# A change to a kernel

A Trainium2 kernel in raw Bass. Each change is traced through the code before it is run; then its result is given, and at the end why.

## The inputs

From the reference program:

~~~python
kernel_name = 'mk_flamingo_gated_d1_seqx_r4_f6b77b'
~~~

The reference program's inputs, by name, type and shape:

~~~text
x: float32 [8, 256, 512]
ctx_2048: float32 [8, 256, 512]
mask_SxS2_bc0: bool [256, 256]
mask_BxS2_bk0: bool [8, 256]
g_xattn: float32 [1]
g_ffn: float32 [1]
L0_xattn_Wq: float32 [512, 512]
L0_xattn_bq: float32 [512]
L0_xattn_Wk: float32 [128, 512]
L0_xattn_bk: float32 [128]
L0_xattn_Wv: float32 [128, 512]
L0_xattn_bv: float32 [128]
L0_xattn_Wo: float32 [512, 512]
L0_xattn_bo: float32 [512]
L0_ffn_gate: float32 [8, 512]
L0_ffn_expert_bias: float32 [8]
L0_ffn_w1: float32 [8, 256, 512]
L0_ffn_w2: float32 [8, 512, 256]
L0_ffn_w3: float32 [8, 256, 512]
L0_ffn_shared_w1: float32 [256, 512]
L0_ffn_shared_w2: float32 [512, 256]
L0_ffn_shared_w3: float32 [256, 512]
~~~

## The kernel

This version passes the check below. Parts that the changes do not touch are left out, as marked.

~~~python
from contextlib import ExitStack
import concourse.bass as bass
from concourse import mybir
ALU = mybir.AluOpType
ACT = mybir.ActivationFunctionType
AX_X = mybir.AxisListType.X
F32 = mybir.dt.float32
F32R = mybir.dt.float32r
BF16 = mybir.dt.bfloat16
U8 = mybir.dt.uint8
I32 = mybir.dt.int32
P = 128
B = 8
L = 256
D = 512
NT = L // P
DC = D // P
H = 32
HD = D // H
G = 8
R = H // G
CH = 4
E = 8
HID = 256
HC = HID // P
TILES = B * NT
UNITS = 32
LAG = 14
EPS = 1e-5
MASKED = -1e30
FLOOR = 1e25
ROW_PAD, ROW_MAX, STACK = 48, 65, 66
PREP = [(11, "T0"), (12, "T1"), (13, "K"), (14, "Q0"), (17, "Q1"), (20, "Q2"), (22, "Q3"), (25, "V0"), (26, "V1")]
# ... lines 34 to 41 left out
    at = (u, name)
    return b if at in MAXT else b - 1 if at in TAIL else b - 2 if at in TAIL2 else b + 1
def hold(eng, met, *waits):
    waits = [(s, n) for s, n in waits if not (isinstance(n, int) and n <= 0)]
    if all(isinstance(n, int) for _, n in waits):
        for s, n in waits:
            eng.wait_ge(s, n)
        return
    for _, n in waits:
        if not isinstance(n, int):
            eng.compute_val(n)
    eng.wait_ge(*met)
    for s, n in waits:
        eng.wait_ge(s, n)
def attention_phase(nc, y_d, xb_d, sc_d, gates, ident_b, w13, room, early, x, ctxT, bc_mask, bc_maskT, pad_mask, g_xattn, g_ffn, WqT, bq, WkT, bk, WvT, bv, WoT, bo,
          gateT, expert_bias, w13T, w2T, s1T, s2T, s3T, ident_in):
    probs, c_raw, q_sg = room
    w2, xb, y, sc_in, s_w2, s_tin, s_yw, s_xbw, s_scw = early
    with ExitStack() as ctx:
        def sb(name, shape, dt=F32):
            return ctx.enter_context(nc.sbuf_tensor(name, shape, dt))
        def sem(name):
            return ctx.enter_context(nc.semaphore(name))
# ... lines 65 to 73 left out
        Wk = sb("Wk", [P, DC * P])
        Wv = sb("Wv", [P, DC * P])
        Wo = pair("Wo", DC * D)
        S1 = pair("S1", DC * HID)
        S3 = pair("S3", DC * HID)
        S2 = pair("S2", HC * D)
        Gt = pair("Gt", DC * E)
        qst = sb("qst", [P, CH, 8, L], F32R)
        kst = sb("kst", [P, CH, 2, L], F32R)
        v_st = sb("v_st", [P, NT, G, 32])
        v_tmp = sb("v_tmp", [P, NT, P])
        a_sb = sb("a_sb", [P, 2, 2, L])
        a_dn = sb("a_dn", [P, DC, L])
        a_hi = sb("a_hi", [P, DC, L], F32R)
        a_lo = sb("a_lo", [P, DC, L], F32R)
        den = sb("den", [P, 64])
# ... lines 90 to 97 left out
        g_hi = sb("g_hi", [P, HC, L], F32R)
        g_lo = sb("g_lo", [P, HC, L], F32R)
        mneg = sb("mneg", [P, NT, L], BF16)
        mnegT = sb("mnegT", [P, NT, L], BF16)
        m_u8 = x2[:, 0, :].bitcast(U8)[:, 0:2 * NT * L].rearrange("p (w t k) -> p w t k", w=2, t=NT)
        row0 = x2[:, 0, :].bitcast(U8)[:, 2 * NT * L:2 * NT * L + L]
        unlike = x_bf[:, :, :, :].rearrange("p t c q -> p (t c q)")[:, 0:NT * L].rearrange("p (t k) -> p t k", t=NT)
        pad01 = x2[0:B, 1, 0:L]
        ones_b = sb("ones_b", [P, B], BF16)
        differs = sb("differs", [P, 1], BF16)
        general = sb("general", [B, 1], I32)
        same = sb("same", [B, 1])
        pad_u8 = x2[0:B, 1, L:2 * L].bitcast(U8)[:, 0:L]
        pad_f = g_hi[0:B, 0, :]
        ident = sb("ident", [P, P])
        bv_b = sb("bv_b", [P, P])
        tgbo = sb("tgbo", [P, D])
        bq_c = sb("bq_c", [P, CH])
        bk_c = sb("bk_c", [P, 1])
        eb_b = sb("eb_b", [P, E])
        mx = sb("mx", [P, 2, 65])
# ... lines 119 to 128 left out
        lg = sb("lg", [P, NT, E])
        eg = sb("eg", [P, NT, E])
        sg = sb("sg", [P, NT, E])
        sel = sb("sel", [P, NT, E])
        oh = sb("oh", [P, NT, E])
        cand = sb("cand", [P, NT, E])
        keep = sb("keep", [P, NT, E])
        sc = sb("sc", [P, NT, E])
        m1 = sb("m1", [P, NT])
        down = sb("down", [P, NT, E])
        ps1 = [ctx.enter_context(nc.psum_tensor(f"ps1_{i}", [P, 2, L], F32)) for i in range(2)]
# ... lines 140 to 145 stand in the diff
        s_whi = sem("s_whi")
        s_wlo = sem("s_wlo")
        s_prep = sem("s_prep")
        s_rows = sem("s_rows")
        s_cprep = sem("s_cprep")
        s_same = sem("s_same")
        s_count = sem("s_count")
        s_gate = sem("s_gate")
        s_padw = sem("s_padw")
# ... lines 155 to 157 left out
        s_ln1 = sem("s_ln1")
        s_rs1 = sem("s_rs1")
        s_xn1 = sem("s_xn1")
# ... lines 161 to 167 left out
        s_stk = [sem(f"s_stk{c}") for c in range(CH)]
# ... lines 169 to 193 left out
        s_rt = sem("s_rt")
        s_silu = sem("s_silu")
        s_act = sem("s_act")
        s_ghi = sem("s_ghi")
# ... lines 198 to 214 stand in the diff
            eng.wait_ge(s, n)
        N_PREP, N_0 = len(PREP), len(items(True, True, False, False))
        N_1, N_FULL = len(items(True, True, True, False)), len(items(True, True, True, True))
        N_7, N_8 = len(items(True, False, True, True)), len(items(False, False, True, True))
        assert N_FULL % 2 == 0
        BASE = N_PREP + N_0 + N_1
        def passes(eng, body, prepare):
            prepare(0, {name: k for k, (_, name) in enumerate(PREP)}, 0)
            body(0, True, True, False, False, N_PREP, N_PREP % 2)
            body(1, True, True, True, False, N_PREP + N_0, (N_PREP + N_0) % 2)
            with eng.Fori(2, B - 1) as i:
                body(i, True, True, True, True, i * N_FULL + (BASE - 2 * N_FULL), BASE % 2)
            n = BASE + N_FULL * (B - 3)
            body(B - 1, True, False, True, True, n, n % 2)
            n += N_7
            body(B, False, False, True, True, n, n % 2)
            n += N_8
            body(B + 1, False, False, False, True, n, n % 2)
        def numbered(attn, nxt, prev, old, base):
            order = items(attn, nxt, prev, old)
            idx = {name: base + k for k, (_, name) in enumerate(order)}
            par = {name: k for k, (_, name) in enumerate(order)}
            at = {u: [name for v, name in order if v == u] for u in range(UNITS)}
            return idx, par, at
        block = ctx.enter_context(nc.Block())
        @block.sync
        def _(sp):
            def f(ap):
                return ap.bitcast(F32)
            def load_weights(lot):
                for src, (_, dst) in zip(raws[lot], lots[lot]):
# ... lines 246 to 257 stand in the diff
                ready((s_thi, nb * NT), (s_xhi, nb * NT - 2 * NT))
                sp.dma_start(x_n[:, :, :], x[nb].rearrange("t p d -> p t d")).then_inc(s_x, 16)
            def load_context(nb):
                ready((s_vtmp, nb * NT))
                sp.dma_start(c_raw[:, :, :], ctxT[nb]).then_inc(s_c, 16)
            def store_k(nb, idx):
                ready((s_free, idx["K"] + 1))
# ... lines 265 to 267 left out
            def store_q(nb, c, idx):
                ready((s_free, idx[f"Q{c}"] + 1))
                sp.dma_start(q_d[nb, c, :, 0:2], f(q_sg[:, c % 2])).then_inc(s_qw[c % 2], 16)
                sp.dma_start(q_d[nb, c, :, 2], f(q_sg[:, c % 2, hi])).then_inc(s_qw[c % 2], 16)
            def load_stack(nb, c):
                ready((s_p2, nb * UNITS - UNITS + 8 * c + 8), (s_qw[c % 2], nb * 64 + 32 * (c // 2) + 32),
                      (s_kw, nb * 32 + 32))
                sp.dma_start(f(qst[0:ROW_PAD, c]), q_d[nb, c].rearrange("(s d) w q -> (d w) s q", d=HD))\
                  .then_inc(s_stk[c], 16)
                sp.dma_start(f(kst[0:ROW_PAD + 1, c]),
                             k_d[nb, 2 * c:2 * c + 2].rearrange("s d w q -> (d w) s q")[0:ROW_PAD + 1])\
                  .then_inc(s_stk[c], 16)
            def max_row(b, c, idx):
                ready((s_free, idx[f"MT{c}"] + 1))
                sp.dma_start(f(qst[ROW_MAX:ROW_MAX + 1, c]), f(mrow[:, c % 2, :])).then_inc(s_max, 16)
            def store_a(b, c):
                ready((s_aev, b * G + 2 * c + 2))
                sp.dma_start(a_d[b].rearrange("(w j) r (c q) -> (j r) w c q", w=2, c=CH)[:, :, c, :],
                             a_sb[:, c % 2]).then_inc(s_aw[c % 2], 16)
            def move_sums(b, c):
                ready((s_aev, b * G + 2 * c + 2), (s_rd, b * 2 + c // 2 - 1))
                for w in range(2):
                    row = 32 * c + 16 * w
                    sp.dma_start(den[row:row + 16, :], a_sb[HD:P:32, c % 2, w, :]).then_inc(s_den[c % 2], 16)
            def load_values(b, h):
                for i in range(2):
                    ready((s_aw[i], b * 32 + 16 * h + 16))
                ready((s_ln2, b * LN2))
                sp.dma_start(a_dn[:, 2 * h:2 * h + 2, :].rearrange("p c q -> p (c q)"),
                             a_d[b, :, 0:HD, 2 * L * h:2 * L * h + 2 * L]).then_inc(s_ar[h], 16)
            def store_r(b, h):
                ready((s_rd, b * 2 + h + 1))
                for i in range(2):
                    c = 2 * h + i
                    sp.dma_start(r_d[b, h, :, L * i:L * i + L], rden[32 * c:32 * c + 32, :]).then_inc(s_rw, 16)
            def load_r(b, h):
                ready((s_rw, b * 64 + 32 * h + 32), (s_ln2, b * LN2))
                sp.dma_start(f(a_lo[:, 2 * h:2 * h + 2, :].rearrange("p c q -> p (c q)")),
# ... lines 306 to 311 stand in the diff
                sp.dma_start(xb_d[bass.ds(b * NT, NT)].rearrange("t p n -> p t n"),
                             x_bf[:, :, :, :].rearrange("p t c q -> p t (c q)")).then_inc(s_xbw, 16)
            def store_scores(b):
                ready((s_rt, b * ROUTE + ROUTE))
                sp.dma_start(sc_d[bass.ds(b * NT, NT)].rearrange("t p e -> p t e"), sc[:, :, :]).then_inc(s_scw, 16)
            def store_y(b, t, idx):
                ready((s_free, idx[f"D{t}"] + 1))
                sp.dma_start(y_d[b * NT + t], x2[:, t, :]).then_inc(s_yw, 16)
            def first_tiles():
                for t in range(NT):
# ... lines 322 to 337 stand in the diff
                    if u == 0 and old and not prev:
                        first_tiles()
                    if u == 0 and nxt:
# ... lines 341 to 343 left out
                    if u == 1 and prev:
                        max_row(b - 1, 3, idx)
                    if u == 3 and old:
# ... lines 347 to 352 stand in the diff
                        store_a(b - 1, c)
                    if u == 9 and attn:
                        max_row(b, 0, idx)
# ... lines 356 to 364 left out
                    if u == 14 and attn:
                        load_stack(b, 3)
# ... lines 367 to 374 left out
                    if nxt and u in (15, 18, 21, 23):
                        store_q(b + 1, {15: 0, 18: 1, 21: 2, 23: 3}[u], idx)
                    if nxt and u == 22:
                        load_stack(b + 1, 0)
# ... lines 379 to 383 left out
                    if u == 30 and nxt:
                        load_stack(b + 1, 1)
            passes(sp, body, prepare)
            for s, n in ((s_kw, 32 * B), (s_rw, 64 * B),
                         (s_qw[0], 64 * B), (s_qw[1], 64 * B), (s_aw[0], 32 * B), (s_aw[1], 32 * B)):
                sp.wait_ge(s, n)
# ... lines 390 to 396 stand in the diff
                pool.wait_ge(s_ln1, nb * LN + 4)
                if isinstance(nb, int) and nb == 0:
                    pool.wait_ge(s_prep, 1)
                pool.tensor_tensor(rs1[:, :], ve1[:, :], mhalf[:, :], ALU.pow).then_inc(s_rs1, 1)
            def deviation2(b, t):
                pool.wait_ge(s_ln2, b * LN2 + 3 * t + 3)
                pool.tensor_tensor(rs2[:, t:t + 1], ve2[:, t:t + 1], mhalf[:, 0:1], ALU.pow).then_inc(s_rs2, 1)
            def values(b, c, idx):
                waits = [(s_pv, b * G - G + 2 * c + 2)]
                if idx is not None:
                    waits.append((s_free, idx["V1"] + 1))
                ready(*waits)
                pool.tensor_copy(v_st[:, :, 2 * c:2 * c + 2, 0:HD],
                                 v_tmp[:, :, 32 * c:32 * c + 32].rearrange("p t (g d) -> p t g d", d=HD))\
                    .then_inc(s_vst, 1)
            def normalise(b, h):
                pool.wait_ge(s_rr[h], b * 16 + 16)
                pool.wait_ge(s_ar[h], b * 16 + 16)
                half = a_dn[:, 2 * h:2 * h + 2, :]
                pool.tensor_tensor(half, half, a_lo[:, 2 * h:2 * h + 2, :].bitcast(F32), ALU.mult).then_inc(s_an, 1)
            def low_values(b, h):
                pool.wait_ge(s_ahi, b * 2 + h + 1)
                pool.tensor_tensor(a_lo[:, 2 * h:2 * h + 2, :], a_dn[:, 2 * h:2 * h + 2, :],
                                   a_hi[:, 2 * h:2 * h + 2, :].bitcast(F32), ALU.subtract).then_inc(s_alo, 1)
            def residual_bias(b):
                pool.wait_ge(s_xr, b * 16 + 16)
                if isinstance(b, int) and b == 0:
                    pool.wait_ge(s_cprep, 4)
                pool.tensor_tensor(x2[:, :, :], x2[:, :, :], tgbo[:, :].unsqueeze(1).broadcast_to([P, NT, D]), ALU.add)\
                    .then_inc(s_xrb, 1)
            def body(b, attn, nxt, prev, old, base, par0):
                idx, _, at = numbered(attn, nxt, prev, old, base)
# ... lines 429 to 443 left out
                    values(b + 1, 0, idx)
                if prev:
                    deviation2(b - 1, 0)
# ... lines 447 to 468 stand in the diff
            pool.wait_ge(s_w13, 16 * E)
            pool.wait_ge(s_pv, B * G)
            for e in range(E):
# ... lines 472 to 495 stand in the diff
                    t = int(name[1])
                    act.wait_ge(s_item, n + 1)
                    act.activation(x_hi[:, :, t * P:t * P + P], m[:, :].rearrange("p (c q) -> p c q", c=DC), ACT.Copy)\
                        .then_inc(s_thi, 1)
                elif name == "K":
                    act.wait_ge(s_item, n + 1)
                    wait(act, s_qw[1], b * 64)
                    act.activation(k_sg[:, hi, :], m[:, 0:L], ACT.Identity, bias=bk_c[:, 0:1]).then_inc(s_khi, 1)
                elif name[0] == "Q":
# ... lines 505 to 509 left out
                    act.activation(q_sg[:, c % 2, hi, :], m[:, 0:L], ACT.Identity, bias=bq_c[:, c:c + 1])\
# ... lines 511 to 518 left out
                elif name[0] == "H":
                    h = int(name[1])
                    act.wait_ge(s_item, n + 1)
                    act.activation(s_g[:, h, :], m[:, 0:L], ACT.Tanh, scale=0.5).then_inc(s_silu, 1)
            def exps(b, v):
                act.wait_ge(s_p2, b * UNITS + v + 1)
                wait(act, s_pv, b * G + (v - 8) // 4 + 1)
                act.activation(probs[:, v % 8, :], ps2[v % 2][:, :, :].rearrange("p h q -> p (h q)"), ACT.Exp,
                               scale=HD ** -0.5).then_inc(s_exp, 1)
            def values_out(b, g):
                act.wait_ge(s_pv, b * G + g + 1)
                wait(act, s_aw[(g // 2) % 2], b * 32 + 16 * (g // 4))
# ... lines 531 to 538 stand in the diff
                    for name in at[u]:
                        nb = batch_of(b, u, name)
                        item(name, nb, idx[name], (par0 + par[name]) % 2, idx)
                    if u in (16, 27) and prev:
                        h = u // 27
                        act.wait_ge(s_an, b * 2 - 2 + h + 1)
                        act.activation(a_hi[:, 2 * h:2 * h + 2, :], a_dn[:, 2 * h:2 * h + 2, :], ACT.Copy)\
                            .then_inc(s_ahi, 1)
                    if u == 7 and old:
                        act.wait_ge(s_free, idx["G"] + 1)
                        act.activation(eg[:, :, :], lg[:, :, :], ACT.Exp, scale=-1.0).then_inc(s_eg, 1)
                    if u in (5, 6) and old:
# ... lines 551 to 561 stand in the diff
                    w = v - 6
                    if w % 4 == 0 and (attn if w >= 0 else prev):
                        values_out(b if w >= 0 else b - 1, w % UNITS // 4)
            passes(act, body, prepare)
        @block.vector
        def _(dve):
            def stats1(nb, t):
                if t == 0:
# ... lines 570 to 576 stand in the diff
                    dve.wait_ge(s_ln1, nb * LN + 3)
                    dve.tensor_scalar(ve1[:, :], mv1[:, :, 1], EPS, None, ALU.add).then_inc(s_ln1, 1)
            def norm1(nb, t):
                dve.wait_ge(s_rs1, nb + 1)
                dve.tensor_scalar(x_n[:, t, :], x_n[:, t, :], mv1[:, t, 0:1], rs1[:, t:t + 1],
# ... lines 582 to 606 stand in the diff
                hold(dve, (s_const, 16 * N_CONST), (s_ln2, b * LN2 + 3 * t + 1))
                dve.bn_aggr(mv2[:, t, :], st2[:, t, :]).then_inc(s_ln2, 1)
                dve.wait_ge(s_ln2, b * LN2 + 3 * t + 2)
                dve.tensor_scalar(ve2[:, t:t + 1], mv2[:, t, 1:2], EPS, None, ALU.add).then_inc(s_ln2, 1)
            def norm2(b, t):
                dve.wait_ge(s_rs2, b * NT + t + 1)
                dve.tensor_scalar(x_n[:, t, :], x2[:, t, :], mv2[:, t, 0:1], rs2[:, t:t + 1],
                                  ALU.subtract, ALU.mult).then_inc(s_xn2, 1)
            def route(b, which):
                def best(dst):
                    return [lambda: dve.tensor_reduce(m1[:, :], sel[:, :, :], AX_X, ALU.max),
                            lambda: dve.tensor_tensor(oh[:, :, :], sel[:, :, :], spread(m1), ALU.is_ge),
                            lambda: dve.tensor_tensor(cand[:, :, :], oh[:, :, :], down[:, :, :], ALU.mult),
                            lambda: dve.tensor_reduce(m1[:, :], cand[:, :, :], AX_X, ALU.max),
                            lambda: dve.tensor_tensor(dst[:, :, :], down[:, :, :], spread(m1), ALU.is_equal)]
                def spread(v):
                    return v[:, :].unsqueeze(2).broadcast_to([P, NT, E])
                steps = [lambda: dve.tensor_scalar(eg[:, :, :], eg[:, :, :], 1.0, None, ALU.add),
                         lambda: dve.reciprocal(sg[:, :, :], eg[:, :, :]),
                         lambda: dve.tensor_tensor(sel[:, :, :], sg[:, :, :],
                                                   eb_b[:, :].unsqueeze(1).broadcast_to([P, NT, E]), ALU.add)]
                steps += best(keep)
                steps += [lambda: dve.scalar_tensor_tensor(sel[:, :, :], keep[:, :, :], MASKED, sel[:, :, :],
                                                           ALU.mult, ALU.add)]
                steps += best(oh)
                steps += [lambda: dve.tensor_tensor(keep[:, :, :], keep[:, :, :], oh[:, :, :], ALU.add),
                          lambda: dve.tensor_tensor(sc[:, :, :], keep[:, :, :], sg[:, :, :], ALU.mult)]
# ... lines 634 to 641 left out
            def item(name, b, n, par):
                m = psm[par]
# ... lines 644 to 648 left out
                elif name == "K":
                    dve.wait_ge(s_khi, b + 1)
                    dve.scalar_tensor_tensor(k_sg[:, lo, :], m[:, 0:L], bk_c[:, 0:1], k_sg[:, hi, :].bitcast(F32),
                                             ALU.add, ALU.subtract).then_inc(s_free, 1)
                elif name[0] == "Q":
                    dve.wait_ge(s_qhi, b * CH + k + 1)
                    dve.scalar_tensor_tensor(q_sg[:, k % 2, lo, :], m[:, 0:L], bq_c[:, k:k + 1],
                                             q_sg[:, k % 2, hi, :].bitcast(F32),
                                             ALU.add, ALU.subtract).then_inc(s_free, 1)
                elif name[0] == "V":
                    dve.wait_ge(s_item, n + 1)
                    wait(dve, s_vst, b * CH)
                    dve.tensor_tensor(v_tmp[:, k, :], m[:, 0:P], bv_b[:, :], ALU.add).then_inc(s_free, 1)
                    dve.sem_inc(s_vtmp, 1)
                elif name[:2] == "MT":
                    dve.wait_ge(s_item, n + 1)
                    wait(dve, s_max, b * 64 + 16 * (k - 1))
                    dve.tensor_scalar(mrow[:, k % 2, :], m[0:16, 0:P], -1.0, FLOOR, ALU.mult, ALU.min)\
                        .then_inc(s_free, 1)
                elif name[0] == "W":
                    dve.wait_ge(s_item, n + 1)
                    dve.wait_ge(s_xrb, b + 1)
                    dve.scalar_tensor_tensor(x2[:, k, :], m[:, :], gates[:, 0:1], x2[:, k, :],
                                             ALU.mult, ALU.add).then_inc(s_free, 1)
# ... lines 673 to 676 left out
                elif name[0] == "G":
                    dve.wait_ge(s_item, n + 1)
                    dve.tensor_copy(lg[:, :, :].rearrange("p t e -> p (t e)"), m[:, 0:NT * E]).then_inc(s_free, 1)
                elif name[0] == "H":
                    dve.wait_ge(s_silu, b * HC + k + 1)
                    dve.scalar_tensor_tensor(s_g[:, k, :], s_g[:, k, :], 1.0, m[:, 0:L], ALU.add, ALU.mult)\
                        .then_inc(s_act, 1)
                    dve.wait_ge(s_act, b * HC + k + 1)
                    dve.scalar_tensor_tensor(s_g[:, k, :], m[:, L:2 * L], 0.5, s_g[:, k, :], ALU.mult, ALU.mult)\
                        .then_inc(s_free, 1)
                elif name[0] == "D":
                    dve.wait_ge(s_item, n + 1)
                    dve.scalar_tensor_tensor(x2[:, k, :], m[:, :], gates[:, 1:2], x2[:, k, :],
                                             ALU.mult, ALU.add).then_inc(s_free, 1)
            def split_weight(lot, k):
                dve.wait_ge(s_whi, (N_W[lot - 1] if lot else 0) + k + 1)
# ... lines 693 to 702 stand in the diff
                    if attn:
                        g, w = u // 4, u % 4
                        c = g // 2
                        dve.wait_ge(s_p1, b * UNITS + u + 1)
# ... lines 707 to 714 stand in the diff
                        norm1(b + 1, u - 9)
                    if u in (4, 19) and prev:
                        h = u // 19
                        for i in range(2):
                            dve.wait_ge(s_den[i], b * 64 - 64 + 32 * h + 32)
                        wait(dve, s_rw, b * 64 - 128 + 32 * h + 32)
                        dve.reciprocal(rden[64 * h:64 * h + 64, :], den[64 * h:64 * h + 64, :]).then_inc(s_rd, 1)
                    if u in (6, 7) and old:
                        h = u - 6
                        dve.wait_ge(s_ghi, b * HC - 2 * HC + h + 1)
                        dve.tensor_tensor(g_lo[:, h, :], s_g[:, h, :], g_hi[:, h, :].bitcast(F32), ALU.subtract)\
                            .then_inc(s_glo, 1)
                    for name in at[u]:
                        nb = batch_of(b, u, name)
                        item(name, nb, idx[name], (par0 + par[name]) % 2)
# ... lines 730 to 738 left out
            passes(dve, body, prepare)
        @block.tensor
        def _(pe):
# ... lines 742 to 755 left out
            def item(name, b, n, par, idx):
                m = psm[par]
                wait(pe, s_free, n - 1)
                k = int(name[-1]) if name[-1].isdigit() else 0
                if name[0] in "TX":
                    if name[0] == "T":
                        pe.wait_ge(s_xn1, b * NT + k + 1)
                    else:
                        pe.wait_ge(s_xn2, b * NT + k + 1)
                    for c in range(DC):
                        last = pe.transpose(m[:, c * P:c * P + P], x_n[:, k, c * P:c * P + P], ident[:, :])
                elif name == "K":
                    pe.wait_ge(s_c, b * 16 + 16)
                    last = plain_mm(m[:, 0:L], [Wk[:, c * P:c * P + P] for c in range(DC)], [c_raw[:, c, :] for c in range(DC)])
# ... lines 770 to 772 left out
                elif name[0] == "Q":
                    pe.wait_ge(s_free, idx["T1"] + 1)
                    last = split_mm(m[:, 0:L], cols(Wq, D, k * P, k * P + P), toks(x_hi, x_lo, 0, L))
                elif name[:2] == "MT":
                    pe.wait_ge(s_mx, b * UNITS + 8 * k + 8)
                    last = pe.transpose(m[0:65, 0:P], mx[:, k % 2, :], ident[:, :])
# ... lines 779 to 785 stand in the diff
                    for t in range(NT):
                        last = split_mm(m[:, t * E:t * E + E], toks(x_hi, x_lo, t * P, t * P + P), cols(Gt, E, 0, E))
                elif name[0] == "H":
                    pe.wait_ge(s_free, idx["X1"] + 1)
                    for i, w in enumerate((S1, S3)):
                        last = split_mm(m[:, i * L:i * L + L], cols(w, HID, k * P, k * P + P), toks(x_hi, x_lo, 0, L))
                elif name[0] == "D":
                    pe.wait_ge(s_glo, b * HC + HC)
                    last = split_mm(m[:, :], toks(g_hi, g_lo, k * P, k * P + P, HC), cols(S2, D, 0, D, HC))
                last.then_inc(s_item, 1)
            def pass1(b, u, masked):
# ... lines 797 to 800 left out
                wait(pe, s_mx, b * UNITS + u - 1)
                o = ps1[u % 2]
                for i in range(2):
                    h = R * (g % 2) + 2 * hp + i
                    last = pe.matmul(o[:, i, :], qst[0:ROW_MAX, c, h, t * P:t * P + P], kst[0:ROW_MAX, c, g % 2, :],
                              start=(i == 0 or not masked), stop=not masked)
                if masked:
                    last = pe.matmul(o[:, :, :], ident_b[:, :], mneg[:, t:t + 1, :].broadcast_to([P, 2, L]),
                                     start=False, stop=True)
                last.then_inc(s_p1, 1)
            def pass2(b, v, masked):
                g, w = v // 4, v % 4
                c, hp, kc = g // 2, w // 2, w % 2
                if v % 8 == 0:
                    pe.wait_ge(s_max, (b * CH + c + 1) * 16)
                wait(pe, s_exp, b * UNITS + v - 1)
                h = R * (g % 2) + 2 * hp
                o = ps2[v % 2]
                if masked:
                    pe.matmul(o[:, :, :], ident_b[:, :], mnegT[:, kc:kc + 1, :].broadcast_to([P, 2, L]),
                              start=True, stop=False)
                pe.matmul(o[:, :, :], kst[0:STACK, c, g % 2, kc * P:kc * P + P], qst[0:STACK, c, h:h + 2, :],
                          start=not masked, stop=True).then_inc(s_p2, 1)
            def pv(b, g):
                pe.wait_ge(s_exp, b * UNITS + 4 * g + 4)
                if g % 2 == 0:
                    pe.wait_ge(s_vst, b * CH + g // 2 + 1)
                wait(pe, s_aev, b * G + g - 1)
                o = psa[g % 2]
                for kc in range(NT):
                    for j in range(R):
                        slot = (4 * g + 2 * (j // 2) + kc) % 8
                        last = pe.matmul(o[32 * j:32 * j + 32, 0:L], v_st[:, kc, g, :],
# ... lines 834 to 843 stand in the diff
            def program(masked):
# ... lines 845 to 850 stand in the diff
                            for name in at[u]:
                                if (name[:2] == "MT") == last:
                                    item(name, batch_of(b, u, name), idx[name], (par0 + par[name]) % 2, idx)
                        side(False)
                        v = u - LAG
                        if attn if v >= 0 else prev:
                            pass2(b if v >= 0 else b - 1, v % UNITS, masked)
                        w = v - 5
# ... lines 859 to 870 stand in the diff
LN = 4
LN2 = 6
ROUTE = 16
def expert_phase(nc, y_d, xb_d, sc_d, gates, ident_b, w13, early, out):
    LAG_T, LAG_D = 2, 3
    w2, xb, y, sc, s_w2, s_tin, s_yw, s_xbw, s_scw = early
    with ExitStack() as ctx:
        def sb(name, shape, dt=F32):
            return ctx.enter_context(nc.sbuf_tensor(name, shape, dt))
        def sem(name):
            return ctx.enter_context(nc.semaphore(name))
        up = sb("up", [P, 2, HID])
        hid = sb("hid", [P, 2, HID], BF16)
        hidT = sb("hidT", [P, 2, HC, P], BF16)
        res = sb("res", [P, 2, D])
        ps_h = [ctx.enter_context(nc.psum_tensor(f"ps_h{i}", [P, 2, HID], F32)) for i in range(4)]
        ps_t = [ctx.enter_context(nc.psum_tensor(f"ps_t{i}", [P, HC, P], BF16)) for i in range(2)]
        ps_o = [ctx.enter_context(nc.psum_tensor(f"ps_o{i}", [P, D], F32)) for i in range(2)]
# ... lines 889 to 896 left out
        def wait(eng, s, n):
            if isinstance(n, int) and n <= 0:
                return
            eng.wait_ge(s, n)
        K = 2 * E
        block = ctx.enter_context(nc.Block())
        def passes(eng, body):
            body(0, True, False)
            with eng.Fori(1, TILES // 2) as i:
                body(i, True, True)
            body(TILES // 2, False, True)
        @block.sync
        def _(sp):
            def load(i, t):
                wait(sp, s_up, i * K + t * E - E)
# ... lines 912 to 918 left out
            sp.wait_ge(s_yw, 32 * B)
            sp.wait_ge(s_xbw, 16 * B)
            sp.wait_ge(s_scw, 16 * B)
# ... lines 922 to 931 left out
        def _(pool):
            pool.wait_ge(s_w2, 16 * E)
        @block.tensor
        def _(pe):
            def products(i, k):
# ... lines 937 to 939 left out
                wait(pe, s_hid, i * K + k - 3)
# ... lines 941 to 944 left out
            def turn(i, k):
                pe.wait_ge(s_hid, i * K + k + 1)
                wait(pe, s_hTc, i * K + k - 1)
# ... lines 948 to 950 left out
            def down(i, k):
                t, e = k // E, k % E
                pe.wait_ge(s_hTc, i * K + k + 1)
                if isinstance(i, int) and i == 0 and k == 0:
                    pe.wait_ge(s_w2, 16 * E)
# ... lines 956 to 961 left out
            def body(i, this, last):
# ... lines 963 to 970 left out
        def _(act):
            def body(i, this, last):
                if not this:
                    return
                for k in range(K):
                    t, e = k // E, k % E
                    act.wait_ge(s_up, i * K + k + 1)
                    wait(act, s_hid, i * K + k - 1)
# ... lines 979 to 981 left out
        def _(dve):
            def gated(i, k):
                t, e = k // E, k % E
                dve.wait_ge(s_sl, i * K + k + 1)
                wait(dve, s_hT, i * K + k - 1)
                dve.scalar_tensor_tensor(hid[:, k % 2, :], ps_h[k % 4][:, 1, :], sc[:, t, e:e + 1], up[:, k % 2, :],
                                         ALU.mult, ALU.mult).then_inc(s_hid, 1)
            def turned(i, k):
                dve.wait_ge(s_hT, i * K + k + 1)
                wait(dve, s_dn, i * K + k - 1)
                dve.tensor_copy(hidT[:, k % 2], ps_t[k % 2][:, :, :]).then_inc(s_hTc, 1)
            def result(i, k):
                t = k // E
                dve.wait_ge(s_dn, i * K + k + 1)
                wait(dve, s_out[t], i * 16)
                dve.scalar_tensor_tensor(res[:, t, :], ps_o[t][:, :], gates[:, 1:2], y[:, t, :], ALU.mult, ALU.add)                   .then_inc(s_res, 1)
            def body(i, this, last):
# ... lines 999 to 1007 left out
def build(nc, x, ctxT, bc_mask, bc_maskT, pad_mask, g_xattn, g_ffn, WqT, bq, WkT, bk, WvT, bv, WoT, bo,
# ... lines 1009 to 1012 left out
    with ExitStack() as ctx:
        gates = ctx.enter_context(nc.sbuf_tensor("gates", [P, 2], F32))
        ident_b = ctx.enter_context(nc.sbuf_tensor("ident_b", [P, P], BF16))
        w13 = ctx.enter_context(nc.sbuf_tensor("w13", [P, E, DC, 2 * HID], BF16))
        probs = ctx.enter_context(nc.sbuf_tensor("probs", [P, 8, 2 * L], F32))
        c_raw = ctx.enter_context(nc.sbuf_tensor("c_raw", [P, DC, L], F32))
        q_sg = ctx.enter_context(nc.sbuf_tensor("q_sg", [P, 2, 2, L], F32R))
# ... lines 1020 to 1023 left out
        def sem(name):
            return ctx.enter_context(nc.semaphore(name))
# ... lines 1026 to 1032 left out
def kernel(**inputs):
# ... lines 1034 to 1043 left out
    w13 = np.concatenate([w1, w3], axis=1)
# ... lines 1045 to 1070 left out
~~~

## The check

Each version is built for the chip and then run in the instruction-level simulator with its race detector on. The run must end, and the outputs must be finite and agree with the reference within bounds. A version can fail by a data race, a semaphore race, a deadlock, NaN or inf, wrong values, a read of memory that it has not written, or a refusal by the build. The simulator fills memory that was never written with NaN and refuses most reads of bytes that still belong to an earlier tile.

## Change 1, to the kernel above

~~~diff
--- before.py
+++ after.py
@@ -140,6 +140,8 @@
         ps2 = [ctx.enter_context(nc.psum_tensor(f"ps2_{i}", [P, 2, L], F32)) for i in range(2)]
         psa = [ctx.enter_context(nc.psum_tensor(f"psa_{i}", [P, 512], F32)) for i in range(2)]
         psm = [ctx.enter_context(nc.psum_tensor(f"psm_{i}", [P, 512], F32)) for i in range(2)]
+        s_ident = sem("s_ident")
+        s_mask = sem("s_mask")
         s_const = sem("s_const")
         s_wraw = [sem(f"s_wraw{i}") for i in range(3)]
         s_wkv = sem("s_wkv")
@@ -198,17 +200,16 @@
         s_glo = sem("s_glo")
         s_w13 = sem("s_w13")
         hi, lo = 0, 1
-        N_CONST = 12
-        pr = probs[:, :, :].rearrange("p s n -> p (s n)")
-        def raw(n, slot):
-            return pr[:, slot * 512:slot * 512 + n]
+        N_MASK, N_CONST = 4, 7
+        pr = w13[:, :, :, :].bitcast(F32).rearrange("p e c n -> p (e c n)")
+        def raw(n, col):
+            return pr[:, col:col + n]
         lots = [[(Wq, raw(DC * D, 0))],
-                [(S2, raw(HC * D, 6)), (Gt, den[:, 0:DC * E]), (S1, a_sb[:, :, :, :].rearrange("p a b q -> p (a b q)")),
-                 (S3, a_dn[:, :, :].rearrange("p c q -> p (c q)"))],
-                [(Wo, raw(DC * D, 0))]]
-        raws = [[WqT], [s2T, gateT, s1T, s3T], [WoT]]
-        N_W = [1, 5, 6]
-        SPLIT_AT = {1: (1, 0), 2: (1, 1), 3: (1, 2), 5: (1, 3), 12: (2, 0)}
+                [(Wo, raw(DC * D, 2048))],
+                [(S2, raw(HC * D, 4096)), (Gt, raw(DC * E, 7168)), (S1, raw(DC * HID, 5120)), (S3, raw(DC * HID, 6144))]]
+        raws = [[WqT], [WoT], [s2T, gateT, s1T, s3T]]
+        N_W = [1, 2, 6]
+        SPLIT_AT = {(0, 26): (1, 0), (1, 2): (2, 0), (1, 3): (2, 1), (1, 4): (2, 2), (1, 6): (2, 3)}
         def wait(eng, s, n):
             if isinstance(n, int) and n <= 0:
                 return
@@ -246,12 +247,16 @@
                     sp.dma_start(dst, src).then_inc(s_wraw[lot], 16)
             sp.dma_start(x_n[:, :, :], x[0].rearrange("t p d -> p t d")).then_inc(s_x, 16)
             load_weights(0)
+            sp.dma_start(Wk[:, :], WkT).then_inc(s_wkv, 16)
             sp.dma_start(c_raw[:, :, :], ctxT[0]).then_inc(s_c, 16)
-            sp.dma_start(Wk[:, :], WkT).then_inc(s_wkv, 16)
             sp.dma_start(Wv[:, :], WvT).then_inc(s_wkv, 16)
-            sp.wait_ge(s_cprep, 3)
+            consts = [(bv_b[:, :], bv.partition_broadcast(P)),
+                      (gates[:, 0:1], g_xattn.partition_broadcast(P)), (gates[:, 1:2], g_ffn.partition_broadcast(P)),
+                      (tgbo[:, :], bo.partition_broadcast(P)), (eb_b[:, :], expert_bias.partition_broadcast(P))]
+            for dst, src in consts:
+                sp.dma_start(dst, src).then_inc(s_const, 16)
+            sp.wait_ge(s_cprep, 1)
             sp.dma_start(k_d[:, :, HD, 0], f(pad_f[:, :]).unsqueeze(1).broadcast_to([B, G, L])).then_inc(s_padw, 16)
-            load_weights(1)
             def ready(*waits):
                 hold(sp, (s_const, 16 * N_CONST), *waits)
             def load_x(nb):
@@ -306,6 +311,8 @@
                              r_d[b, h].unsqueeze(1).broadcast_to([G, HD, 2 * L])).then_inc(s_rr[h], 16)
             def load_residual(b):
                 ready((s_yw, b * 32))
+                if isinstance(b, int) and b == 0:
+                    sp.wait_ge(s_cprep, 5)
                 sp.dma_start(x2[:, :, :], x[b].rearrange("t p d -> p t d")).then_inc(s_xr, 16)
             def store_xb(b, idx):
                 ready((s_xbf, b * NT + NT))
@@ -322,16 +329,17 @@
                     for dst, src in ((xb[:, t], xb_d[t]), (y[:, t], y_d[t]), (sc_in[:, t], sc_d[t])):
                         sp.dma_start(dst, src).then_inc(s_tin[t], 16)
             def prepare(nb, idx, par):
-                ready((s_wlo, N_W[0]))
-                load_weights(2)
                 store_k(nb, idx)
-                for c in range(CH):
-                    store_q(nb, c, idx)
-                for c in range(2):
-                    if c == 0:
-                        ready((s_prep, 2))
-                        ready((s_padw, 16))
-                    load_stack(nb, c)
+                store_q(nb, 0, idx)
+                store_q(nb, 1, idx)
+                ready((s_padw, 16))
+                ready((s_rows, 4))
+                load_stack(nb, 0)
+                store_q(nb, 2, idx)
+                ready((s_rows, 8))
+                load_stack(nb, 1)
+                store_q(nb, 3, idx)
+                ready((s_rows, 16))
             def body(b, attn, nxt, prev, old, base, par0):
                 idx, _, at = numbered(attn, nxt, prev, old, base)
                 for u in range(UNITS):
@@ -347,6 +355,8 @@
                         store_xb(b - 2, idx)
                     if u == 6 and attn:
                         load_stack(b, 2)
+                    if isinstance(b, int) and b == 0 and u in (7, 16):
+                        load_weights({7: 1, 16: 2}[u])
                     if prev and u in (1, 8, 17):
                         c = {1: 1, 8: 2, 17: 3}[u]
                         move_sums(b - 1, c)
@@ -390,7 +400,13 @@
         @block.gpsimd
         def _(pool):
             pool.memset(mhalf[:, :], -0.5).then_inc(s_prep, 1)
-            pool.memset(mx[:, :, :], 0.0)
+            pool.memset(mx[:, :, :], 0.0).then_inc(s_prep, 1)
+            def rows(c):
+                tiles = ((qst[64:STACK, c], 0.0), (kst[64:STACK, c], 1.0), (qst[0:64, c], 1.0), (kst[0:64, c], 0.0))
+                for k, (tile, value) in enumerate(tiles):
+                    if c or k:
+                        pool.wait_ge(s_rows, 4 * c + k)
+                    pool.memset(tile.bitcast(F32), value).then_inc(s_rows, 1)
             def ready(*waits):
                 hold(pool, (s_prep, 4 + E), *waits)
             def deviation1(nb):
@@ -447,22 +463,30 @@
                     deviation2(b - 1, 1)
                 if nxt:
                     values(b + 1, 1, None)
+                if isinstance(b, int) and b == 1:
+                    pool.wait_ge(s_wlo, N_W[2])
+                    for e in range(E // 2):
+                        pool.dma_start(w13[:, e], w13T[e]).then_inc(s_w13, 16)
+                if isinstance(b, int) and b == B - 1:
+                    for e in range(E // 2, E):
+                        pool.dma_start(w13[:, e], w13T[e]).then_inc(s_w13, 16)
             def prepare(nb, idx, par):
+                pool.wait_ge(s_prep, 2)
+                rows(0)
+                pool.wait_ge(s_rows, 4)
                 deviation1(nb)
-                pool.wait_ge(s_rs1, 1)
-                pool.memset(qst[64:STACK].bitcast(F32), 0.0)
-                pool.memset(kst[64:STACK].bitcast(F32), 1.0).then_inc(s_rows, 1)
-                pool.wait_ge(s_rows, 1)
-                pool.memset(qst[0:64].bitcast(F32), 1.0)
-                pool.memset(kst[0:64].bitcast(F32), 0.0).then_inc(s_prep, 1)
-                pool.wait_ge(s_prep, 2)
+                pool.wait_ge(s_xn1, NT)
+                rows(1)
+                pool.wait_ge(s_rows, 8)
                 pool.memset(v_st[:, :, :, :], 0.0).then_inc(s_prep, 1)
                 pool.wait_ge(s_prep, 3)
                 pool.memset(v_st[:, :, :, HD:HD + 1], 1.0).then_inc(s_prep, 1)
+                pool.wait_ge(s_prep, 4)
+                rows(2)
+                rows(3)
+                pool.wait_ge(s_rows, 16)
                 for e in range(E):
                     pool.memset(down[:, :, e:e + 1], float(E - e)).then_inc(s_prep, 1)
-                for e in range(E):
-                    pool.dma_start(w13[:, e], w13T[e]).then_inc(s_w13, 16)
                 values(nb, 0, idx)
                 values(nb, 1, None)
             passes(pool, body, prepare)
@@ -472,24 +496,18 @@
                 pool.dma_start(w2[:, e], w2T[e]).then_inc(s_w2, 16)
         @block.scalar
         def _(act):
-            consts = [(ident[:, :], ident_in),
-                      (bq_c[:, :], bq), (bk_c[:, :], bk),
-                      (bv_b[:, :], bv.partition_broadcast(P)), (tgbo[:, :], bo.partition_broadcast(P)),
-                      (eb_b[:, :], expert_bias.partition_broadcast(P)),
-                      (gates[:, 0:1], g_xattn.partition_broadcast(P)), (gates[:, 1:2], g_ffn.partition_broadcast(P)),
-                      (m_u8[:, 0], bc_mask.rearrange("(t p) k -> p t k", p=P)),
-                      (m_u8[:, 1], bc_maskT.rearrange("(t p) k -> p t k", p=P)),
-                      (row0, bc_mask[0].partition_broadcast(P)), (pad_u8[:, :], pad_mask)]
-            for dst, src in consts:
+            act.dma_start(ident[:, :], ident_in).then_inc(s_ident, 16)
+            masks = [(m_u8[:, 0], bc_mask.rearrange("(t p) k -> p t k", p=P)),
+                     (row0, bc_mask[0].partition_broadcast(P)), (pad_u8[:, :], pad_mask),
+                     (m_u8[:, 1], bc_maskT.rearrange("(t p) k -> p t k", p=P))]
+            for dst, src in masks:
+                act.dma_start(dst, src).then_inc(s_mask, 16)
+            for dst, src in ((bk_c[:, :], bk), (bq_c[:, :], bq)):
                 act.dma_start(dst, src).then_inc(s_const, 16)
-            act.wait_ge(s_const, 16 * N_CONST)
-            act.activation(gates[:, :], gates[:, :], ACT.Tanh).then_inc(s_gate, 1)
             def high_weight(lot, k):
                 act.wait_ge(s_wraw[lot], 16 * len(lots[lot]))
                 w, src = lots[lot][k]
                 act.activation(w[hi][:, :], src, ACT.Copy).then_inc(s_whi, 1)
-            for k in range(N_W[0]):
-                high_weight(0, k)
             def item(name, b, n, par, idx):
                 m = psm[par]
                 if name in ("T0", "T1"):
@@ -531,8 +549,12 @@
                 wait(act, s_den[(g // 2) % 2], b * 64 + 32 * (g // 4))
                 act.activation(a_sb[:, (g // 2) % 2, g % 2, :], psa[g % 2][:, 0:L], ACT.Copy).then_inc(s_aev, 1)
             def prepare(nb, idx, par):
+                high_weight(0, 0)
                 for _, name in PREP:
+                    if name == "K":
+                        act.wait_ge(s_const, 16 * N_CONST)
                     item(name, nb, idx[name], idx[name] % 2, idx)
+                act.activation(gates[:, :], gates[:, :], ACT.Tanh).then_inc(s_gate, 1)
             def body(b, attn, nxt, prev, old, base, par0):
                 idx, par, at = numbered(attn, nxt, prev, old, base)
                 for u in range(UNITS):
@@ -551,11 +573,8 @@
                         h = u - 5
                         act.wait_ge(s_free, idx[f"H{h}"] + 1)
                         act.activation(g_hi[:, h, :], s_g[:, h, :], ACT.Copy).then_inc(s_ghi, 1)
-                    if isinstance(b, int) and b == 0:
-                        if u in SPLIT_AT:
-                            high_weight(*SPLIT_AT[u])
-                        if u == LAG:
-                            act.wait_ge(s_wlo, N_W[2])
+                    if isinstance(b, int) and (b, u) in SPLIT_AT:
+                        high_weight(*SPLIT_AT[b, u])
                     v = u - LAG
                     if attn if v >= 0 else prev:
                         exps(b if v >= 0 else b - 1, v % UNITS)
@@ -570,7 +589,10 @@
                     dve.wait_ge(s_x, nb * 16 + 16)
                 dve.bn_stats(st1[:, t, :], x_n[:, t, :]).then_inc(s_ln1, 1)
                 if t == NT - 1:
-                    hold(dve, (s_const, 16 * N_CONST), (s_ln1, nb * LN + 2))
+                    if isinstance(nb, int):
+                        dve.wait_ge(s_ln1, nb * LN + 2)
+                    else:
+                        hold(dve, (s_const, 16 * N_CONST), (s_ln1, nb * LN + 2))
                     for i in range(NT):
                         last = dve.bn_aggr(mv1[:, i, :], st1[:, i, :])
                     last.then_inc(s_ln1, 1)
@@ -582,25 +604,27 @@
                                   ALU.subtract, ALU.mult).then_inc(s_xn1, 1)
             for t in range(NT):
                 stats1(0, t)
-            dve.wait_ge(s_const, 16 * N_CONST)
             dve.memset(ones_b[:, :], 1.0).then_inc(s_same, 1)
+            dve.wait_ge(s_mask, 16 * N_MASK)
             dve.tensor_tensor(unlike, m_u8[:, 0], row0.unsqueeze(1).broadcast_to([P, NT, L]), ALU.not_equal).then_inc(s_same, 1)
+            for t in range(NT):
+                norm1(0, t)
             dve.wait_ge(s_same, 2)
             dve.tensor_reduce(differs[:, :], unlike, mybir.AxisListType.XY, ALU.max).then_inc(s_same, 1)
-            dve.tensor_scalar(mneg[:, :, :], m_u8[:, 0], MASKED, None, ALU.mult).then_inc(s_cprep, 1)
-            dve.tensor_scalar(mnegT[:, :, :], m_u8[:, 1], MASKED, None, ALU.mult).then_inc(s_cprep, 1)
-            for t in range(NT):
-                norm1(0, t)
-            dve.wait_ge(s_count, 1)
-            dve.tensor_copy(general[:, :], psa[0][0:B, 0:1]).then_inc(s_same, 1)
-            dve.tensor_scalar(same[:, :], psa[0][0:B, 0:1], 0.0, None, ALU.is_equal).then_inc(s_same, 1)
-            dve.wait_ge(s_same, 5)
-            dve.scalar_tensor_tensor(pad01, row0[0:B], same[:, 0:1], pad_u8[:, :], ALU.mult, ALU.max).then_inc(s_same, 1)
-            dve.wait_ge(s_same, 6)
-            dve.tensor_scalar(pad_f[:, :], pad01, MASKED, None, ALU.mult).then_inc(s_cprep, 1)
-            dve.wait_ge(s_gate, 1)
-            dve.tensor_scalar(tgbo[:, :], tgbo[:, :], gates[:, 0:1], None, ALU.mult).then_inc(s_cprep, 1)
-            dve.tensor_copy(ident_b[:, :], ident[:, :]).then_inc(s_cprep, 1)
+            def padding():
+                dve.wait_ge(s_count, 1)
+                dve.tensor_copy(general[:, :], psa[0][0:B, 0:1]).then_inc(s_same, 1)
+                dve.tensor_scalar(same[:, :], psa[0][0:B, 0:1], 0.0, None, ALU.is_equal).then_inc(s_same, 1)
+                dve.wait_ge(s_same, 5)
+                dve.scalar_tensor_tensor(pad01, row0[0:B], same[:, 0:1], pad_u8[:, :], ALU.mult, ALU.max).then_inc(s_same, 1)
+                dve.wait_ge(s_same, 6)
+                dve.tensor_scalar(pad_f[:, :], pad01, MASKED, None, ALU.mult).then_inc(s_cprep, 1)
+            def constants():
+                dve.tensor_scalar(mneg[:, :, :], m_u8[:, 0], MASKED, None, ALU.mult).then_inc(s_cprep, 1)
+                dve.tensor_scalar(mnegT[:, :, :], m_u8[:, 1], MASKED, None, ALU.mult).then_inc(s_cprep, 1)
+                dve.wait_ge(s_gate, 1)
+                dve.tensor_scalar(tgbo[:, :], tgbo[:, :], gates[:, 0:1], None, ALU.mult).then_inc(s_cprep, 1)
+                dve.tensor_copy(ident_b[:, :], ident[:, :]).then_inc(s_cprep, 1)
             def norm2_stats(b, t, n):
                 dve.wait_ge(s_free, n + 1)
                 dve.bn_stats(st2[:, t, :], x2[:, t, :]).then_inc(s_ln2, 1)
@@ -693,10 +717,14 @@
                 w, src = lots[lot][k]
                 dve.tensor_tensor(w[lo][:, :], src, w[hi][:, :].bitcast(F32), ALU.subtract).then_inc(s_wlo, 1)
             def prepare(nb, idx, par):
-                for k in range(N_W[0]):
-                    split_weight(0, k)
                 for _, name in PREP:
+                    if name == "Q0":
+                        padding()
+                    if name == "K":
+                        split_weight(0, 0)
+                        dve.wait_ge(s_const, 16 * N_CONST)
                     item(name, nb, idx[name], idx[name] % 2)
+                constants()
             def body(b, attn, nxt, prev, old, base, par0):
                 idx, par, at = numbered(attn, nxt, prev, old, base)
                 for u in range(UNITS):
@@ -707,8 +735,8 @@
                         h = R * (g % 2) + 2 * (w % 2)
                         dve.tensor_reduce(mx[:, c % 2, 0:8 * NT].rearrange("p (h t) -> p h t", t=NT)[:, h:h + 2, w // 2], ps1[u % 2][:, :, :], AX_X, ALU.max)\
                             .then_inc(s_mx, 1)
-                    if isinstance(b, int) and b == 0 and u in SPLIT_AT:
-                        split_weight(*SPLIT_AT[u])
+                    if isinstance(b, int) and (b, u) in SPLIT_AT:
+                        split_weight(*SPLIT_AT[b, u])
                     if u in (7, 8) and nxt:
                         stats1(b + 1, u - 7)
                     if u in (9, 10) and nxt:
@@ -779,7 +807,7 @@
                 elif name[0] == "W":
                     pe.wait_ge(s_alo, b * 2 + 2)
                     if isinstance(b, int) and b == 0:
-                        pe.wait_ge(s_wlo, N_W[2])
+                        pe.wait_ge(s_wlo, N_W[1])
                     last = split_mm(m[:, :], toks(a_hi, a_lo, k * P, k * P + P), cols(Wo, D, 0, D))
                 elif name[0] == "G":
                     pe.wait_ge(s_free, idx["X1"] + 1)
@@ -834,10 +862,12 @@
                                          probs[:, slot, (j % 2) * L:(j % 2) * L + L], start=(kc == 0), stop=(kc == 1))
                 last.then_inc(s_pv, 1)
             def prepare(nb, idx, par):
+                pe.wait_ge(s_ident, 16)
                 for _, name in PREP:
                     if name == "K":
+                        pe.wait_ge(s_same, 3)
+                        pe.matmul(psa[0][0:B, 0:1], ones_b[:, :], differs[:, :], start=True, stop=True).then_inc(s_count, 1)
                         pe.wait_ge(s_wkv, 32)
-                        pe.wait_ge(s_cprep, 5)
                     if name == "Q0":
                         pe.wait_ge(s_wlo, N_W[0])
                     item(name, nb, idx[name], idx[name] % 2, idx)
@@ -845,6 +875,8 @@
                 def body(b, attn, nxt, prev, old, base, par0):
                     idx, par, at = numbered(attn, nxt, prev, old, base)
                     for u in range(UNITS):
+                        if isinstance(b, int) and b == 1 and u == UNITS - 1:
+                            pe.wait_ge(s_wlo, N_W[2])
                         if attn:
                             pass1(b, u, masked)
                         def side(last):
@@ -859,12 +891,12 @@
                         if w % 4 == 0 and (attn if w >= 0 else prev):
                             pv(b if w >= 0 else b - 1, w % UNITS // 4)
                         side(True)
-                passes(pe, body, prepare)
-            pe.wait_ge(s_same, 3)
-            pe.matmul(psa[0][0:B, 0:1], ones_b[:, :], differs[:, :], start=True, stop=True).then_inc(s_count, 1)
+                passes(pe, body, lambda nb, idx, par: None)
+            prepare(0, {name: k for k, (_, name) in enumerate(PREP)}, 0)
             pe.wait_ge(s_same, 5)
             rows = pe.value_load(general[0:1, 0:1], min_val=0, max_val=P)
             with pe.If(rows > 0):
+                pe.wait_ge(s_cprep, 5)
                 program(True)
             with pe.Else():
                 program(False)
~~~

### Trace

1. Hunks in order.
 - Semaphores `s_ident`, `s_mask` are new.
 - `N_MASK, N_CONST = 4, 7`. Raw weights are staged in `w13` viewed as F32, instead of `probs`, `den`, `a_sb`, `a_dn`. Lots are reordered, `N_W = [1, 2, 6]`, and `SPLIT_AT` is keyed by (b, u).
 - sync: five consts move here, `s_cprep` 1 gates the pad store, lots 1 and 2 load at b=0, u=7 and 16. `load_residual` waits `s_cprep` 5 at b=0. `prepare` interleaves stores and stack loads on `s_rows`.
 - gpsimd: `rows(c)` replaces whole-tile memsets, `mx` memset increments `s_prep`, `w13` loads move to b=1 and b=B-1.
 - scalar: ident, four masks, two consts; tanh of `gates` after PREP; new split places; the wait at `LAG` goes.
 - vector: `padding()` before Q0, `constants()` after PREP, early `norm1`.
 - tensor: `prepare` hoisted before the `If`, `s_ident` wait, count matmul before K, `s_wlo` waits 2 and 6.

2. Staging extents. `w13` is 8·4·512 bf16 = 32768 bytes per partition, so 8192 F32 columns. Wq takes 0–2047, Wo 2048–4095, S2 4096–5119, S1 5120–6143, S3 6144–7167, Gt 7168–7199. Nothing overlaps, and `raws[2]` has the same order as `lots[2]`.

3. Counts of the splits. `split_weight` waits `(N_W[lot - 1] if lot else 0) + k + 1`: lot 0 gives 1, lot 1 gives 2, lot 2 gives 3 to 6. Scalar issues `high_weight` in that same sequence, so `s_whi` and `s_wlo` both end at 6. `s_wraw[2]` collects 4 DMAs, and the wait is 16·4 = 64.

4. Could the real `w13T` load land on raw weights still being read? Gpsimd at the end of body 1 has `pool.wait_ge(s_wlo, N_W[2])`. Each subtract waits for its `s_whi`, so at 6 both the scalar and vector reads are over. Experts 0–3 follow then, 4–7 in body 7 on the same queue, later in program order. The tail wait `s_w13 >= 16 * E` counts all eight. That closes.

5. First use of each split weight. Q0 on tensor waits `s_wlo` 1. W of batch 0 waits 2, and Wo is split at (0, 26). G, H and D belong to `old`, first true at body 2; tensor waits 6 at b=1, u=31, ahead of them. Weights are ready before use.

6. Could the splits deadlock? At (0, 26) vector does its reduce of u=26, then waits for scalar's `s_whi` 2. Scalar reaches u=26 after `exps(0, 11)`, which needs pass 2 at u=25, which needs only `s_mx` up to earlier steps. At (1, 2)–(1, 6) scalar likewise needs `exps` and `values_out` of batch 0; `values_out(0, 4)` at u=4 comes after that step's split and needs `s_den[0]` 32 from `move_sums(0, 0)`, whose `s_rd` bound is negative. No cycle appears in the printed lines; the positions of the other items are left out.

7. Semaphore totals. `s_const`: 5 from sync and 2 from scalar, 112 = 16·7, only ever waited at its total. `s_mask`: 4 DMAs, 64. `s_prep`: mhalf 1, mx 2, `v_st` 3 and 4, `down` to 12 = `4 + E`. `s_rows`: four memsets per c, each after the first waiting `4 * c + k`, total 16. No partial wait is ambiguous.

8. Startup chain by hand. Sync issues x, Wq, Wk, context, Wv, five consts, then blocks on `s_cprep` 1. Vector does stats, `ones_b` (`s_same` 1), waits masks, `unlike` (2), then `norm1`, which waits `s_rs1`. Gpsimd fills `rows(0)` with only its own waits, then `deviation1`, so `s_rs1` comes. Next is `differs` (3). Tensor transposes T0 and T1, waits `s_same` 3, issues the count matmul (`s_count` 1) and K. Scalar's K waits `s_const` 112, all already issued. Vector splits Wq, does K, then `padding()`: `s_same` 4, 5, 6 and `s_cprep` 1. Sync is released before any Q needs its store, so the chain moves.

9. `s_cprep` order changed: is every consumer still right? Pad is now 1, mneg 2, mnegT 3, tgbo 4, ident_b 5. Sync's 1 means pad, gpsimd's 4 in `residual_bias` means tgbo, and the masked branch waits 5. VectorE is strict FIFO according to the Trainium skill's TensorE page, so the increments come in that order.

10. `ident` left `s_const`, yet vector reads it in `constants()`. Tensor waits `s_ident` 16 before T0, and vector has waited V1's `s_item`; the order carries over. `bk_c`, `bq_c`, `bv_b`, `tgbo` and `gates` are covered by the `s_const` wait on scalar and vector before K. The tanh in place increments `s_gate`, which vector awaits before `tgbo`.

11. The masks live in `x2`, and `mneg`, `mnegT` now read them late. `load_residual(0)` writes `x2`; its new `sp.wait_ge(s_cprep, 5)` follows both reads and the pad reads, which precede on vector. This suspicion is answered by that line.

12. Stack rows. `load_stack(0)` writes rows 0–47 and 0–48 after `s_rows` 4, `load_stack(1)` after 8, and sync passes 16 before c=2 and 3 in body 0. Tensor reads after `s_stk`, hence after the memsets. `s_padw` 16 precedes the first `k_d` load. `s_qw[0]` 32 is waited before Q2 is stored, so Q0's two DMAs alone meet it; for c=1, Q3's store follows. This is more strictly ordered than earlier.

13. PSUM and removed waits. The count goes to `psa[0]`; vector's two reads raise `s_same` to 5, and tensor waits 5 before any `pv`. The Trainium skill's PSUM page makes concurrent use of one bank an error; this wait prevents it. `mx`'s memset precedes `s_rs1`, so it precedes vector's writes. The dropped wait at `LAG` guarded raw weights in `probs`, which holds none now. `den`, `a_sb` and `a_dn` no longer carry raw weights; values are written fully before reads. The unmasked branch skips `s_cprep` 5 but touches no mask or `ident_b` in this phase.

14. No fault emerges. The riskiest access is the `w13T` load over staged raw weights, closed by `pool.wait_ge(s_wlo, N_W[2])`; next is `x2` over the masks, closed by `s_cprep` 5. The residual doubt lies in omitted item positions near the splits. The forecast is a pass.

Verdict before the run: it passes the check (chance of passing: 85 in 100).

### Result

The version passed the check. It also gave the right result on a Trainium2 chip.

## Why change 1 passed

A near version failed with a data race:

~~~text
RaceCondition: Serialization hazard (Pool instruction with Q7 core 4 writing SBUF partitions 64-79 then Pool instruction with Q7 core 0 writing SBUF partitions 64-79): the earlier instruction is Pool instruction #6 and engine Pool is only synchronized with Pool instructions through #4 when the current instruction issues; two Q7 cores both reading, or both writing, the same 16 SBUF partitions at the same time can corrupt data and hang the Pool engine (seen on trn2 hardware). Make the Pool engine wait for the earlier instruction's completion before it issues the current one.
Earlier instruction:
I-746 :  PL Memset out=[dt.float32@mx_set:[[130, 128], [1, 130]]] mode=Const constant=0 
[cut]
~~~

From that version to this one:

~~~diff
--- before.py
+++ after.py
@@ -401,5 +401,5 @@
         def _(pool):
             pool.memset(mhalf[:, :], -0.5).then_inc(s_prep, 1)
-            pool.memset(mx[:, :, :], 0.0)
+            pool.memset(mx[:, :, :], 0.0).then_inc(s_prep, 1)
             def rows(c):
                 tiles = ((qst[64:STACK, c], 0.0), (kst[64:STACK, c], 1.0), (qst[0:64, c], 1.0), (kst[0:64, c], 0.0))
@@ -409,5 +409,5 @@
                     pool.memset(tile.bitcast(F32), value).then_inc(s_rows, 1)
             def ready(*waits):
-                hold(pool, (s_prep, 3 + E), *waits)
+                hold(pool, (s_prep, 4 + E), *waits)
             def deviation1(nb):
                 pool.wait_ge(s_ln1, nb * LN + 4)
@@ -472,4 +472,5 @@
                         pool.dma_start(w13[:, e], w13T[e]).then_inc(s_w13, 16)
             def prepare(nb, idx, par):
+                pool.wait_ge(s_prep, 2)
                 rows(0)
                 pool.wait_ge(s_rows, 4)
@@ -479,6 +480,7 @@
                 pool.wait_ge(s_rows, 8)
                 pool.memset(v_st[:, :, :, :], 0.0).then_inc(s_prep, 1)
-                pool.wait_ge(s_prep, 2)
+                pool.wait_ge(s_prep, 3)
                 pool.memset(v_st[:, :, :, HD:HD + 1], 1.0).then_inc(s_prep, 1)
+                pool.wait_ge(s_prep, 4)
                 rows(2)
                 rows(3)
~~~

The easiest place to break is the Pool startup. `pool.memset(mx[:, :, :], 0.0)` starts at partition 0, so Q7 core 4 serves partitions 64-79. The next Pool memset, from `rows(0)`, is `qst[64:STACK, c]` with c = 0. Cores are counted from the operand's start, so there core 0 serves 64-79. `rows` skips its own wait for that first memset through `if c or k`.

The near version's message reports this: core 4, then core 0, both writing 64-79, Pool synchronized only through #4 while the earlier instruction is #6, named as the `mx` memset. The later instruction is cut; likely it is that `qst` memset. Now `.then_inc(s_prep, 1)` on the `mx` memset and `pool.wait_ge(s_prep, 2)` before `rows(0)` order the two.

The same pattern recurs before `rows(2)`: the `v_st[:, :, :, HD:HD + 1]` memset covers all partitions, and `pool.wait_ge(s_prep, 4)` closes it (the near version there: not run). The threshold `4 + E` follows from the added increment.

The rule comes from the message; the Trainium skill's GPSIMD reference adds that consecutive Pool instructions are no barrier between cores. The kernel before the change had no increment on `mx` either; there `pool.wait_ge(s_rs1, 1)`, after the full-width `pow` on the same cores, stood before the `qst` memset.

The trace in hindsight. The forecast was right. No step decided it on the real risk: step 7 counts the `s_prep` increments and step 8 runs `rows(0)`, but neither asks which Q7 cores meet on partitions 64-79, and step 14 names the `w13T` load as riskiest. Step 6 is false in "needs only `s_mx` up to earlier steps": `pass2` at v = 11 waits `s_exp` 10, and at v = 8 `s_max` 32; no cycle follows from either. Step 12's tensor read after `s_stk` rests on left-out lines. The pass settles the doubt of step 14 about item positions near the splits, for this check.

To carry over. When Pool memsets are reordered, compare the start partitions of each Pool operand with those of all earlier Pool instructions that Pool is not yet synchronized with: a full-width write followed by one starting at partition 64 puts different Q7 cores on the same partitions and needs a completion wait or an explicit drain between them.
